# A change to a kernel

A Trainium2 kernel in raw Bass. Each change is traced through the code before it is run; then its result is given, and at the end why.

## The inputs

The reference program's inputs, by name, type and shape:

~~~text
x: float32 [1, 1024, 128]
ctx_1024: float32 [1, 6404, 128]
L0_xattn_Wq: float32 [128, 128]
L0_xattn_bq: float32 [128]
L0_xattn_Wk: float32 [128, 128]
L0_xattn_bk: float32 [128]
L0_xattn_Wv: float32 [128, 128]
L0_xattn_bv: float32 [128]
L0_xattn_Wo: float32 [128, 128]
L0_xattn_bo: float32 [128]
L0_ffn_Wg: float32 [128, 8]
L0_ffn_A: float32 [8, 128, 16]
L0_ffn_B: float32 [8, 16, 128]
L1_xattn_ptb_gamma: float32 [128]
L1_xattn_W_fused: float32 [128, 2176]
L1_xattn_W_attn_out: float32 [1024, 128]
L1_xattn_W_ff_out: float32 [512, 128]
L1_xattn_ca_gamma: float32 [128]
L1_xattn_ca_ctx_gamma: float32 [128]
L1_xattn_W_q: float32 [128, 1024]
L1_xattn_W_kv: float32 [128, 128]
L1_xattn_W_out: float32 [1024, 128]
L1_ffn_w_gate: float32 [384, 128]
L1_ffn_w_up: float32 [384, 128]
L1_ffn_w_down: float32 [128, 384]
~~~

## The kernel

This version passes the check below. Parts that the changes do not touch are left out, as marked.

~~~python
from contextlib import ExitStack
import numpy as np
import concourse.bass as bass
from concourse import mybir
F32 = mybir.dt.float32
F16 = mybir.dt.float16
BF16 = mybir.dt.bfloat16
ALU = mybir.AluOpType
ACT = mybir.ActivationFunctionType
AX = mybir.AxisListType
RMAX = bass.bass_isa.ReduceOp.max
P = 128
D = 128
T = 1024
NT = T // P
CTX = 6404
KT = -(-CTX // P)
CTXP = KT * P
HALF = 512
H = 16
HD0 = 8
HD1 = 64
# ... lines 23 to 31 left out
QMAX = 32767.0
NCH = -(-CTX // HALF)
CW = [min(HALF, CTX - c * HALF) for c in range(NCH)]
PCH = -(-CTXP // HALF)
PW = [min(HALF, CTXP - c * HALF) for c in range(PCH)]
# ... lines 37 to 42 stand in the diff
    def __init__(self, eng, sem, base=0, per=None):
        self.eng, self.sem, self.base, self.n, self.per = eng, sem, base, 0, per
    def __call__(self, ins):
        self.n += 1
        ins.then_inc(self.sem, 1)
# ... lines 48 to 50 left out
def build(nc, a, out):
    with ExitStack() as ctx:
# ... lines 53 to 57 left out
        def sem(name):
            if name not in sems:
                sems[name] = ctx.enter_context(nc.semaphore(name))
            return sems[name]
        arena_a = sb("arena_a", [P, G0 * CTXP // 2])
        arena_b = sb("arena_b", [P, H * T // 2])
        arena_c = sb("arena_c", [P, CTXP])
        arena_d = sb("arena_d", [P, 7680])
        arena_e = sb("arena_e", [P, H * HALF])
        probs = sb("probs", [P, 3, 2 * HALF])
        def view(arena, at, shape, dt=F32):
            n = int(np.prod(shape))
            words = n if dt == F32 else n // 2
            v = arena[:, at:at + words]
            if dt != F32:
                v = v.bitcast(dt)
            if len(shape) == 2:
                v = v.rearrange("p (a b) -> p a b", a=shape[0])
            if len(shape) == 3:
                v = v.rearrange("p (a b c) -> p a b c", a=shape[0], b=shape[1])
            return v
        k0 = view(arena_a, 0, [G0 * CTXP], F16)
        q0 = view(arena_b, 0, [H * T], F16)
        ctx_t = view(arena_c, 0, [CTXP])
        v0 = view(arena_d, 0, [KT, H * 9])
        o0 = view(arena_e, 0, [G0, T])
# ... lines 84 to 91 left out
        c_nat = view(arena_e, 0, [KT, D])
        c_t = view(arena_d, 0, [CTXP])
        k1 = view(arena_c, 0, [CTXP], F16)
        k2 = view(arena_c, CTXP // 2, [CTXP], F16)
        v1 = view(arena_a, H * T // 2, [KT, HD1])
        wkv_c = view(arena_e, 6528, [3 * HD1])
        q2 = view(arena_a, 0, [H * T], F16)
        q1 = view(arena_b, 0, [H * T], F16)
        o1 = view(arena_e, 0, [H, HALF])
        wq1 = view(arena_e, 0, [H, P])
        wkv_s = view(arena_e, 2048, [3 * HD1])
        wff = view(arena_e, 2240, [2 * FFI])
        wffo = view(arena_e, 3264, [FFI // P, D])
        gated = view(arena_e, 3776, [FFI // P, T])
        k1s = view(arena_d, 0, [T], F16)
        k2s = view(arena_d, T // 2, [T], F16)
        v1s = view(arena_d, T, [NT, HD1])
# ... lines 109 to 114 stand in the diff
        up = view(arena_b, 0, [3, T])
        gate = view(arena_b, 3072, [3, T])
        sig = view(arena_c, 0, [3, T])
        tmp = view(arena_c, 3072, [3, T])
        x = sb("x", [P, NT, D])
        xn = sb("xn", [P, NT, D])
        xt = sb("xt", [P, T])
        ident = sb("ident", [P, P])
        ident16 = sb("ident16", [P, P], F16)
        identb = sb("identb", [P, P], BF16)
        mask_kq = sb("mask_kq", [P, P], BF16)
        mask_qk = sb("mask_qk", [P, P], BF16)
        zeros16 = sb("zeros16", [P, P], F16)
        sel_sum = sb("sel_sum", [P, P])
        ones = sb("ones", [P, P])
        cols = sb("cols", [P, 34])
        shift_rows = sb("shift_rows", [P, 4 * P], F16)
        v_stage = sb("v_stage", [P, 3, HD1])
        mpart = sb("mpart", [P, 16])
        mx = sb("mx", [P, 16])
        mrest = sb("mrest", [P, 2, 16])
        recip = sb("recip", [P, HALF])
        stats = probs[:, 2, 0:6 * KT].rearrange("p (t s) -> p t s", s=6)
        mv = probs[:, 2, 320:320 + 2 * KT].rearrange("p (t s) -> p t s", s=2)
        sdev = probs[:, 2, 430:430 + KT]
        rstd = probs[:, 2, 490:490 + KT]
        hi_tmp = [probs[:, 0, 256 * i:256 * i + 256].bitcast(F16) for i in range(2)]
        hm_tmp = [probs[:, 0, 512 + 256 * i:768 + 256 * i].bitcast(F16) for i in range(2)]
        hn = probs[:, 0, :].rearrange("p (t d) -> p t d", t=NT)
        y_tmp = [probs[:, 1, 512 * i:512 * i + 512] for i in range(2)]
        kb0 = [cols[:, g:g + 1] for g in range(4)]
        qb0 = [cols[:, 4 + h:5 + h] for h in range(H)]
        C_QS, C_KLO, C_QLO, C_PAD0, C_ONE1, C_PAD1, C_Q1, C_GP, C_GC, C_GX = range(20, 30)
        def col(i, lo=0, hi=P):
            return cols[lo:hi, i:i + 1]
        ps_s = ps("ps_s", [P, 2, 2 * HALF])
        ps_o = ps("ps_o", [P, HALF])
# ... lines 152 to 157 stand in the diff
            return ps_t[:, :] if c % 3 == 2 else ps_m[:, 0:HALF] if c % 3 == 0 and c < NCH - 1 else ps_m[:, HALF:]
        ds = bass.ds
        block = ctx.enter_context(nc.Block())
        @block.sync
        def _(sp):
# ... lines 163 to 169 left out
            load(ones[:, :], a["ones"], "const_in")
            load(ident16[:, :], a["ident16"], "const_in")
            load(probs[:, 0, 0:2 * P], a["masks"], "masks_in")
# ... lines 173 to 181 left out
            for i in range(4):
                lo, hi = i * CTXP // 4, (i + 1) * CTXP // 4
                load(ctx_t[:, lo:hi], a["ctx_t"][:, lo:hi], "ctx_in")
# ... lines 185 to 200 left out
        def _(pe):
            def mm(o, l, r, start=True, stop=True):
                return pe.matmul(o, l, r, start=start, stop=stop, skip_group_check=True)
            def ln_transposes(name, src, nt):
                pe.wait_ge(sem(name + "_xn"), 1)
                for i in range(0, nt, 4):
                    if i >= 16:
                        pe.wait_ge(sem(name + "_t"), i // 4 - 3)
                    for t in range(i, min(i + 4, nt)):
# ... lines 210 to 218 stand in the diff
            pe.wait_ge(sem("w0_in"), 16 * 8)
            pe.wait_ge(sem("ctx_in"), 16 * 4)
            with pe.Fori(0, PCH - 1) as c:
                for g in range(G0):
                    pe.wait_ge(sem("k0_split"), 4 * c + g + 1)
                    mm(banks[g], wk0[:, g, :], ctx_t[:, ds(c * HALF, HALF)]).then_inc(sem("k0_mm"), 1)
            for g in range(G0):
                pe.wait_ge(sem("k0_split"), 4 * (PCH - 1) + g + 1)
                mm(banks[g][:, 0:PW[-1]], wk0[:, g, :], ctx_t[:, HALF * (PCH - 1):CTXP]).then_inc(sem("k0_mm"), 1)
            for i in range(PCH):
# ... lines 229 to 232 left out
                for t in range(4 * i, min(4 * i + 4, KT)):
                    o = banks[i % 4][:, (t % 4) * P:(t % 4 + 1) * P]
                    mm(o, ctx_t[:, t * P:(t + 1) * P], wv0, stop=False)
                    last = mm(o, ones[0:1, :], rows0[0:1, 0:P], start=False)
                last.then_inc(sem("v0_mm"), 1)
            pe.wait_ge(sem("v0_evac"), PCH)
            ln_transposes("ln_a0", xn, NT)
            pe.wait_ge(sem("ln_a0_t"), 2)
            for i in range(2 * H):
                if i >= 4:
                    pe.wait_ge(sem("q0_split"), i - 3)
                mm(banks[i % 4], wq0[:, i // 2, :], xt[:, (i % 2) * HALF:(i % 2 + 1) * HALF]).then_inc(sem("q0_mm"), 1)
            pe.wait_ge(sem("q0_split"), 2 * H)
            def q0_at(b):
                return (b // 2) * (4 * T) + (b % 2) * HALF
            def max_chunk0(b, n, c):
                m = 208 * b + 13 * n + c
                pe.wait_ge(sem("m0_red"), m + 2 if c in (1, NCH - 1) else m + 1)
                mm(mslot3(c)[:, 0:CW[c]], q0[:, ds(q0_at(b) + (n // 4) * T + (n % 4) * P, P)],
                   k0[:, ds((b // 2) * CTXP + c * HALF, CW[c])]).then_inc(sem("m0_mm"), 1)
            def shift0(b):
                pe.wait_ge(sem("m0_parts"), b + 1)
                for t in range(4):
                    last = mm(ps_t[:, t * P:(t + 1) * P], shift_rows[:, t * P:(t + 1) * P], ident16[:, :])
                last.then_inc(sem("m0_turned"), 1)
            def scores0(b, kt, hp):
                i = 102 * b + 2 * kt + hp
                pe.wait_ge(sem("p0_exp"), i + 1)
                for j in range(2):
                    last = mm(ps_s[:, hp, j * HALF:(j + 1) * HALF], k0[:, ds((b // 2) * CTXP + kt * P, P)],
# ... lines 263 to 309 left out
            for i in range(8):
                if i >= 4:
                    pe.wait_ge(sem("o0_norm"), i - 3)
                mm(banks[i % 4], sel_sum[:, :], o0[:, i // 2, (i % 2) * HALF:(i % 2 + 1) * HALF]).then_inc(sem("sum0_mm"), 1)
# ... lines 314 to 333 left out
            for t in range(NT):
                mm(banks[t // 4][:, (t % 4) * P:(t % 4 + 1) * P], xt[:, t * P:(t + 1) * P], moe_b).then_inc(sem("moe_out"), 1)
            pe.wait_ge(sem("x2"), 1)
            ln_transposes("ln_cx", c_nat, KT)
            pe.wait_ge(sem("ln_cx_t"), PCH)
            for i in range(PCH):
                if i >= 4:
                    pe.wait_ge(sem("k1_split"), i - 3)
                mm(banks[i % 4][:, 0:PW[i]], wkv_c[:, 0:P], c_t[:, i * HALF:i * HALF + PW[i]]).then_inc(sem("k1_mm"), 1)
            for i in range(7):
# ... lines 344 to 347 left out
                for t in range(8 * i, min(8 * i + 8, KT)):
                    last = mm(banks[i % 4][:, (t % 8) * HD1:(t % 8 + 1) * HD1], c_t[:, t * P:(t + 1) * P], wkv_c[:, P:P + HD1])
# ... lines 350 to 354 left out
            for i in range(8):
                if i >= 2:
                    pe.wait_ge(sem("ff_done"), i - 1)
                r, hf = i // 2, i % 2
                mm(banks[2 * (i % 2)], wff[:, r * P:(r + 1) * P], xt[:, hf * HALF:(hf + 1) * HALF])
                mm(banks[2 * (i % 2) + 1], wff[:, FFI + r * P:FFI + (r + 1) * P], xt[:, hf * HALF:(hf + 1) * HALF])\
                    .then_inc(sem("ff_mm"), 1)
            pe.wait_ge(sem("ff_done"), 8)
            for t in range(NT):
                for r in range(FFI // P):
                    last = mm(banks[t // 4][:, (t % 4) * P:(t % 4 + 1) * P], gated[:, r, t * P:(t + 1) * P], wffo[:, r, :],
# ... lines 366 to 368 left out
            for hf in range(2):
                mm(banks[hf], wkv_s[:, 0:P], xt[:, hf * HALF:(hf + 1) * HALF]).then_inc(sem("k1s_mm"), 1)
            for t in range(NT):
                last = mm(banks[2][:, t * HD1:(t + 1) * HD1], xt[:, t * P:(t + 1) * P], wkv_s[:, P:P + HD1])
# ... lines 373 to 375 left out
            def queries1(name):
                for i in range(2 * H):
                    if i >= 4:
                        pe.wait_ge(sem(name + "_split"), i - 3)
# ... lines 380 to 401 stand in the diff
                parts = [(P * t, HALF), (HALF, T)] if t < 4 else [(P * t, T)]
                for lo, hi in parts:
                    mm(sl[:, lo:hi], k1s[:, t * P:(t + 1) * P], q1[:, ds(h * T + lo, hi - lo)], True, False)
                for lo, hi in parts:
                    mm(sl[:, lo:hi], k2s[:, t * P:(t + 1) * P], q2[:, ds(h * T + lo, hi - lo)], False, False)
# ... lines 407 to 416 stand in the diff
                    for hf in range(2):
# ... lines 418 to 450 stand in the diff
                                  wproj[:, h, :], h == 0, h == H - 1)
                last.then_inc(sem(name), 1)
            project1("sp_mm", "s_o")
            ln_transposes("ln_ca", hn, NT)
# ... lines 455 to 457 left out
            def max_chunk1(h, r, c):
                m = 104 * h + 13 * r + c
                pe.wait_ge(sem("m1_red"), m + 2 if c == 0 else m + 1)
                mm(mslot(c)[:, 0:CW[c]], q1[:, ds(h * T + r * P, P)], k1[:, c * HALF:c * HALF + CW[c]]).then_inc(sem("m1_mm"), 1)
            def scores1(h, kt, slot, first=False):
                i = 51 * h + kt
                pe.wait_ge(sem("p1_exp"), i + 2 if first else i + 1)
                for n, (k, q) in enumerate(((k1, q1), (k2, q2))):
                    for hf in range(2):
                        last = mm(ps_s[:, slot, hf * HALF:(hf + 1) * HALF], k[:, ds(kt * P, P)],
                                  q[:, ds(h * T + hf * HALF, HALF)], n == 0, n == 1)
                last.then_inc(sem("s1_mm"), 1)
            def pv1(h, kt, slot, start, stop):
# ... lines 471 to 473 left out
                for hf in range(2):
                    last = mm(ps_o[64 * hf:64 * hf + 64, :], v_stage[:, slot, :],
                              probs[:, slot, hf * HALF:(hf + 1) * HALF], start, stop)
                last.then_inc(sem("o1_mm"), 1)
            def head_c(h, more):
                pe.wait_ge(sem("c_shifted"), 2 * h + 2)
                scores1(h, 0, 0, True)
                for u in range(3):
                    scores1(h, u + 1, (u + 1) % 2)
                    if u == 0:
                        pe.wait_ge(sem("c_o"), h + 2)
                    pv1(h, u, u, u == 0, False)
                def group(r, last_group):
                    for u in range(6):
                        kt = 3 + 6 * r + u
                        if more:
# ... lines 490 to 493 left out
                        if last_group and more and u >= 4:
                            shift1("c", h + 1, u - 4)
                        pv1(h, kt, u % 3, False, last_group and u == 5)
                with pe.Fori(0, 7) as r:
# ... lines 498 to 501 left out
                sums1("c", h, [acc_v, acc_g], more)
            with pe.Fori(0, NT) as r:
                for c in range(NCH):
                    max_chunk1(0, r, c)
            shift1("c", 0, 0)
            shift1("c", 0, 1)
            with pe.Fori(0, H - 1) as h:
                head_c(h, True)
            head_c(H - 1, False)
            project1("cp_mm", "c_o")
            pe.wait_ge(sem("qw_deq"), 1)
            for i in range(9):
                last = pe.transpose(ps_m[:, i * P:(i + 1) * P] if i < 8 else ps_t[:, 0:P], qwq[:, i // 3, i % 3, :], ident[:, :])
            last.then_inc(sem("qw_mm"), 1)
            ln_transposes("ln_f1", xn, NT)
            pe.wait_ge(sem("qx"), 1)
            pe.wait_ge(sem("qw_t"), 1)
            for w in range(2):
                for i in range(6):
# ... lines 521 to 523 left out
                    mm(banks[n % 4], qwt[:, w, i // 2, :], xt[:, (i % 2) * HALF:(i % 2 + 1) * HALF]).then_inc(sem("ug_mm"), 1)
            pe.wait_ge(sem("ug_evac"), 12)
            pe.wait_ge(sem("o_q"), 1)
            for t in range(NT):
                for c in range(3):
                    last = mm(banks[t // 4][:, (t % 4) * P:(t % 4 + 1) * P], gate[:, c, t * P:(t + 1) * P], qwt[:, 2, c, :],
                              c == 0, c == 2)
                last.then_inc(sem("down_mm"), 1)
        @block.vector
        def _(dve):
            link = Chain(dve, sem("dve_link"))
            dve.sem_inc(sem("k0_split"), 4)
            dve.sem_inc(sem("m0_red"), 3)
# ... lines 537 to 545 stand in the diff
                return t3.rearrange("p a b -> p (a b)")
            def layernorm(name, src, dst, nt):
                for t in range(nt):
                    last = dve.bn_stats(stats[:, t, :], src[:, t, :])
                link(last)
# ... lines 551 to 553 left out
                dve.tensor_scalar(sdev[:, 0:nt], mv[:, 0:nt, 1], EPS, None, ALU.add).then_inc(sem(name + "_var"), 1)
                dve.wait_ge(sem(name + "_sd"), 1)
                link(dve.reciprocal(rstd[:, 0:nt], sdev[:, 0:nt]))
                for t in range(nt):
                    last = dve.tensor_scalar(dst[:, t, :], src[:, t, :], mv[:, t, 0:1], rstd[:, t:t + 1], ALU.subtract, ALU.mult)
# ... lines 559 to 561 left out
            layernorm("ln_a0", x, xn, NT)
            dve.wait_ge(sem("masks_in"), 16)
            dve.tensor_copy(identb[:, :], ident[:, :])
            dve.tensor_copy(mask_kq[:, :], probs[:, 0, 0:P])
            link(dve.tensor_copy(mask_qk[:, :], probs[:, 0, P:2 * P]))
            dve.sem_inc(sem("masks"), 1)
            def split_k0(i, g, dst, w):
                dve.wait_ge(sem("k0_hi"), i + 1)
                dve.tensor_scalar(hm_tmp[g % 2][:, 0:w], hi_tmp[g % 2][:, 0:w], col(C_KLO), None, ALU.mult)\
                    .then_inc(sem("k0_masked"), 1)
                dve.wait_ge(sem("k0_masked"), i + 1)
                dve.scalar_tensor_tensor(out=dst, in0=banks[g][:, 0:w], scalar=kb0[g], in1=hm_tmp[g % 2][:, 0:w],
                                         op0=ALU.add, op1=ALU.subtract).then_inc(sem("k0_split"), 1)
            with dve.Fori(0, PCH - 1) as c:
                for g in range(G0):
                    split_k0(4 * c + g, g, k0[:, ds(c * HALF + g * CTXP, HALF)], HALF)
            for g in range(G0):
                at = g * CTXP + (PCH - 1) * HALF
                split_k0(4 * (PCH - 1) + g, g, k0[:, at:at + PW[-1]], PW[-1])
            dve.wait_ge(sem("k0_split"), 4 * PCH + 4)
            for g in range(G0):
                last = dve.tensor_scalar(k0[:, g * CTXP + CTX:(g + 1) * CTXP], zeros16[:, 0:CTXP - CTX], col(C_PAD0), None, ALU.add)
            last.then_inc(sem("k0_pad"), 1)
            def q0_finish(i):
                dve.wait_ge(sem("q0_hi"), i + 1)
                link(dve.tensor_scalar(hm_tmp[i % 2], hi_tmp[i % 2], col(C_QLO), None, ALU.mult))
# ... lines 588 to 599 left out
            rows8 = shift_rows[:, 0:8 * 32].rearrange("p (t r) -> p t r", r=32)
            def negated_parts(link_sem, base, ready, part, mxv, rest):
                ch = Chain(dve, sem(link_sem), base, 4)
                ch(dve.tensor_scalar(part(0), mxv, -1.0, None, ALU.mult))
                ch(dve.scalar_tensor_tensor(out=rest(0), in0=mxv, scalar=-1.0, in1=part(0), op0=ALU.mult, op1=ALU.subtract))
                ch(dve.tensor_copy(part(1), rest(0)))
                ch(dve.tensor_tensor(rest(1), rest(0), part(1), ALU.subtract))
                dve.tensor_copy(part(2), rest(1)).then_inc(sem(ready), 1)
                ch.check()
            def unit0(b, n):
                dve.wait_ge(sem("m0_unit"), 16 * b + n + 1)
                for c in range(NCH):
                    dve.wait_ge(sem("m0_mm"), 208 * b + 13 * n + c + 1)
                    dve.tensor_reduce(mpart[:, c:c + 1], mslot3(c)[:, 0:CW[c]], AX.X, ALU.max).then_inc(sem("m0_red"), 1)
                dve.wait_ge(sem("m0_red"), 208 * b + 13 * n + NCH + 3)
                dve.tensor_reduce(mx[:, ds(n, 1)], mpart[:, 0:NCH], AX.X, ALU.max).then_inc(sem("m0_unit"), 1)
            def shift_block0(b):
# ... lines 617 to 622 left out
                for j in range(4):
                    q = q0[32 * j:32 * j + 32, ds((b // 2) * (4 * T) + (b % 2) * HALF + j * T, HALF)]
                    dve.tensor_tensor(q, ps_t[32 * j:32 * j + 32, :], q, ALU.add).then_inc(sem("q0_shifted"), 1)
# ... lines 626 to 631 left out
            for i in range(8):
# ... lines 633 to 635 left out
                dve.tensor_tensor(o, o, y_tmp[i % 2], ALU.mult).then_inc(sem("o0_norm"), 1)
            dve.wait_ge(sem("proj0_mm"), 1)
            link(dve.tensor_tensor(flat(x[:, :, :]), ps_s[:, 0, :], flat(x[:, :, :]), ALU.add))
            dve.sem_inc(sem("x1"), 1)
# ... lines 640 to 665 left out
            dve.tensor_tensor(flat(xn[:, :, :]).rearrange("p (a r) -> p a r", r=R), ps_s[:, 0, :].rearrange("p (a r) -> p a r", r=R),
                              flat(ex).unsqueeze(2).broadcast_to([P, NT * E, R]), ALU.mult).then_inc(sem("moe_hw"), 1)
            dve.wait_ge(sem("moe_out"), NT)
            link(dve.tensor_tensor(flat(x[:, :, :]), ps_s[:, 0, :], flat(x[:, :, :]), ALU.add))
            dve.sem_inc(sem("x2"), 1)
            dve.wait_ge(sem("ctx1_in"), 32)
            layernorm("ln_cx", c_nat, c_nat, KT)
# ... lines 673 to 677 left out
            layernorm("ln_a1", x, xn, NT)
            dve.wait_ge(sem("ln_a1_xn"), 1)
            layernorm("ln_pb", xn, hn, NT)
            dve.wait_ge(sem("ln_pb_t"), 2)
            for i in range(8):
# ... lines 683 to 686 left out
                link(dve.tensor_scalar(e, e, 1.0, None, ALU.add))
                link(dve.reciprocal(e, e))
                link(dve.tensor_tensor(e, banks[2 * (i % 2) + 1], e, ALU.mult))
                dve.tensor_tensor(g, banks[2 * (i % 2)], e, ALU.mult).then_inc(sem("ff_done"), 1)
            dve.wait_ge(sem("ffo_mm"), 1)
            dve.tensor_tensor(flat(xn[:, :, :]), ps_s[:, 0, :], flat(xn[:, :, :]), ALU.add).then_inc(sem("y_ff"), 1)
            for i in range(2):
                dve.wait_ge(sem("k1s_hi"), i + 1)
                s = slice(i * HALF, (i + 1) * HALF)
                dve.tensor_tensor(k2s[0:64, s], banks[i][0:64, :], k1s[0:64, s], ALU.subtract).then_inc(sem("k1s_split"), 1)
            def split_queries(name):
                for i in range(2 * H):
                    dve.wait_ge(sem(name + "_hi"), i + 1)
                    lo = q1[64:128, i * HALF:(i + 1) * HALF]
                    dve.scalar_tensor_tensor(out=lo, in0=banks[i % 4][64:128, :], scalar=HD1 ** -0.5, in1=lo,
                                             op0=ALU.mult, op1=ALU.subtract).then_inc(sem(name + "_split"), 1)
            split_queries("qs")
            def shift_parts1(k, h):
                negated_parts(k + "_link", 4 * h, k + "_parts", lambda p: rows8[:, :, p], mx[:, 0:NT], lambda p: mrest[:, p, 0:NT])
            def shift_add1(k, h, r):
                dve.wait_ge(sem(k + "_turned"), 2 * h + r + 1)
                dve.tensor_scalar(q2[64:96, ds(h * T + r * HALF, HALF)], ps_t[64:96, :], col(C_Q1, 64, 96), None, ALU.add)\
                    .then_inc(sem(k + "_shifted"), 1)
            def normalise1(k, h):
                dve.wait_ge(sem(k + "_sums"), h + 2)
                dve.reciprocal(recip[:, :], ps_t[:, :]).then_inc(sem(k + "_recip"), 1)
# ... lines 713 to 749 stand in the diff
                                         halves[:, i], ALU.add)
            link(last)
            layernorm("ln_ca", xn, hn, NT)
            split_queries("qc")
            def reduce1(h, r, c):
# ... lines 755 to 757 left out
                dve.tensor_reduce(mpart[:, c:c + 1], mslot(c)[:, 0:CW[c]], AX.X, ALU.max).then_inc(sem("m1_red"), 1)
            def unit1(h, r):
                dve.wait_ge(sem("m1_red"), 104 * h + 13 * r + NCH + 2)
                dve.tensor_reduce(mx[:, ds(r, 1)], mpart[:, 0:NCH], AX.X, ALU.max).then_inc(sem("m1_unit"), 1)
            def add_v(h, n, slot=0):
                dve.wait_ge(sem("p1_exp"), 51 * h + 3 * n + 3)
                dve.wait_ge(sem("c_add_v"), 17 * h + n + 1)
                dve.tensor_tensor(acc_v, acc_v, probs[:, 0, :], ALU.add).then_inc(sem("c_add_v"), 1)
            def head_c(h, more):
                dve.wait_ge(sem("p1_exp"), 51 * h + 3)
                dve.wait_ge(sem("c_sums"), h + 1)
                dve.tensor_copy(acc_v, probs[:, 0, :]).then_inc(sem("c_add_v"), 1)
                def group(r, last_group):
                    for u in range(6):
                        if more:
# ... lines 773 to 778 left out
                        if last_group and more and u == 3:
                            dve.wait_ge(sem("m1_unit"), 8 * (h + 1) + 8 + 1)
                            shift_parts1("c", h + 1)
                            shift_add1("c", h + 1, 0)
                            shift_add1("c", h + 1, 1)
                with dve.Fori(0, 7) as r:
                    group(r, False)
                group(7, True)
                normalise1("c", h)
            with dve.Fori(0, NT) as r:
# ... lines 789 to 798 left out
            halves = x[:, :, :].rearrange("p (f i) d -> p i f d", f=2)
# ... lines 800 to 812 left out
            link(dve.tensor_tensor(wqb, wb, winv.unsqueeze(2).broadcast_to([P, NB, BLK]), ALU.mult))
            link(dve.tensor_scalar(wqb, wqb, ROUND, ROUND, ALU.add, ALU.subtract))
            link(dve.tensor_scalar(wqb, wqb, 7.0, -8.0, ALU.min, ALU.max))
            dve.tensor_tensor(wqb, wqb, wscale.unsqueeze(2).broadcast_to([P, NB, BLK]), ALU.mult).then_inc(sem("qw_deq"), 1)
            layernorm("ln_f1", x, xn, NT)
# ... lines 818 to 821 left out
            def quantise(n, z, done=None):
                dve.tensor_reduce(amax[n], z, AX.X, ALU.max, apply_absolute_value=True).then_inc(sem("q_amax"), 1)
                dve.wait_ge(sem("q_gmax"), n + 1)
                link(dve.tensor_scalar(scale[n], gmax[n], 1.0 / QMAX, 1e-12, ALU.mult, ALU.max))
                link(dve.reciprocal(inv[n], scale[n]))
                link(dve.tensor_scalar(z, z, inv[n], ROUND, ALU.mult, ALU.add))
                link(dve.tensor_scalar(z, z, ROUND, QMAX, ALU.subtract, ALU.min))
                last = dve.tensor_scalar(z, z, -QMAX - 1.0, scale[n], ALU.max, ALU.mult)
                if done:
                    last.then_inc(sem(done), 1)
# ... lines 832 to 841 left out
            link(dve.tensor_scalar(sigf, sigf, 1.0, None, ALU.add))
            link(dve.reciprocal(sigf, sigf))
            link(dve.tensor_scalar(sigf, sigf, 65536.0, ROUND, ALU.mult, ALU.add))
            link(dve.tensor_scalar(sigf, sigf, ROUND, 0.0, ALU.subtract, ALU.max))
            link(dve.tensor_scalar(sigf, sigf, 65535.0, 1.0 / 65536.0, ALU.min, ALU.mult))
            link(dve.tensor_tensor(tmpf, gatef, sigf, ALU.mult))
            quantise(3, tmpf)
            link(dve.tensor_tensor(gatef, tmpf, upf, ALU.mult))
            quantise(4, gatef, "o_q")
            for t in range(NT):
                dve.wait_ge(sem("down_mm"), 4 * (t // 4) + 4)
                dve.tensor_tensor(x[:, t, :], banks[t // 4][:, (t % 4) * P:(t % 4 + 1) * P], x[:, t, :], ALU.add)\
                    .then_inc(sem("y_out"), 1)
        @block.scalar
# ... lines 856 to 861 stand in the diff
                act.wait_ge(sem(name + "_var"), 1)
                act.activation(sdev[:, 0:nt], sdev[:, 0:nt], ACT.Sqrt).then_inc(sem(name + "_sd"), 1)
            def columns(name, dst, nt, gamma=None):
                for i in range(0, nt, 4):
                    n = min(4, nt - i) * P
                    act.wait_ge(sem(name + "_mm"), i // 4 + 1)
                    act.activation(dst[:, i * P:i * P + n], banks[i // 4 % 4][:, 0:n], ACT.Copy,
# ... lines 869 to 877 left out
            with act.Fori(0, PCH - 1) as c:
# ... lines 879 to 884 left out
            for i in range(PCH):
                act.wait_ge(sem("v0_mm"), i + 1)
                n = min(4, KT - 4 * i)
                for t in range(n):
                    last = act.activation(v0h[:, 4 * i + t, :, 0:HD0],
                                          banks[i % 4][:, t * P:(t + 1) * P].rearrange("p (h c) -> p h c", c=HD0), ACT.Copy)
                last.then_inc(sem("v0_evac"), 1)
            columns("ln_a0", xt, NT)
            for i in range(2 * H):
                act.wait_ge(sem("q0_y"), i + 1)
                act.activation(hi_tmp[i % 2], y_tmp[i % 2], ACT.Copy).then_inc(sem("q0_hi"), 1)
            act.preload_act_table(ACT.Exp)
            act.wait_ge(sem("v0_evac"), PCH)
            def exp0(b, n, u):
# ... lines 899 to 901 left out
                act.activation(v_stage[:, u, 0:36], v0[:, ds(kt, 1), ds((b // 2) * 36, 36)].rearrange("p a b -> p (a b)"),
                               ACT.Copy).then_inc(sem("v0_staged"), 1)
                for hp in range(2):
                    act.wait_ge(sem("s0_mm"), 2 * i + hp + 1)
                    act.wait_ge(sem("o0_mm"), i + 2 + hp)
                    act.activation(probs[:, (2 * u + hp) % 3, :], ps_s[:, hp, :], ACT.Exp).then_inc(sem("p0_exp"), 1)
            def block0(b, more):
# ... lines 909 to 916 left out
                act.activation(o0[:, ds(b // 2, 1), ds((b % 2) * HALF, HALF)].rearrange("p a b -> p (a b)"), ps_o[:, :], ACT.Copy)\
                    .then_inc(sem("o0_evac"), 1)
            exp0(0, 0, 0)
            with act.Fori(0, 7) as b:
# ... lines 921 to 926 left out
            act.activation(ex, ex, ACT.Exp).then_inc(sem("moe_exp"), 1)
            act.wait_ge(sem("moe_tr"), 1)
            act.activation(xt[:, :], ps_s[:, 1, :], ACT.Copy).then_inc(sem("moe_ht"), 1)
            sqrt("ln_cx", KT)
            columns("ln_cx", c_t, KT, col(C_GC))
            act.wait_ge(sem("k2_const"), 3)
            for i in range(PCH):
                act.wait_ge(sem("k1_mm"), i + 1)
                act.activation(k1[:, i * HALF:i * HALF + PW[i]], banks[i % 4][:, 0:PW[i]], ACT.Copy).then_inc(sem("k1_hi"), 1)
            for i in range(7):
                act.wait_ge(sem("v1_mm"), i + 1)
                n = min(8, KT - 8 * i)
                act.activation(v1[:, 8 * i:8 * i + n, :].rearrange("p a b -> p (a b)"), banks[i % 4][:, 0:n * HD1], ACT.Copy)\
# ... lines 940 to 943 left out
            for i in range(8):
                act.wait_ge(sem("ff_mm"), i + 1)
                if i >= 2:
                    act.wait_ge(sem("ff_done"), i - 1)
                act.activation(y_tmp[i % 2], banks[2 * (i % 2) + 1], ACT.Exp, scale=-1.0).then_inc(sem("ff_exp"), 1)
            for i in range(2):
                act.wait_ge(sem("k1s_mm"), i + 1)
                act.activation(k1s[:, i * HALF:(i + 1) * HALF], banks[i], ACT.Copy).then_inc(sem("k1s_hi"), 1)
            act.wait_ge(sem("v1s_mm"), 1)
            act.activation(v1s.rearrange("p a b -> p (a b)"), banks[2], ACT.Copy).then_inc(sem("v1s_evac"), 1)
            def hi_queries(name):
                for i in range(2 * H):
                    act.wait_ge(sem(name + "_mm"), i + 1)
                    s = slice(i * HALF, (i + 1) * HALF)
# ... lines 958 to 970 stand in the diff
            act.preload_act_table(ACT.Exp)
            ps_flat = ps_s[:, :, :].rearrange("p a b -> p (a b)")
            with act.Fori(0, H) as h:
                with act.Fori(0, KT // 3) as n:
                    for u in range(3):
                        i = 51 * h + 3 * n + u
                        act.wait_ge(sem("o1_mm"), i + 1)
                        act.activation(v_stage[:, u, :], v1[:, ds(3 * n + u, 1), :].rearrange("p a b -> p (a b)"), ACT.Copy)\
# ... lines 979 to 984 left out
                        act.activation(probs[:, u, :], ps_flat[:, ds(((n + u) % 2) * (2 * HALF), 2 * HALF)], ACT.Exp)\
                            .then_inc(sem("p1_exp"), 1)
            act.wait_ge(sem("qw_mm"), 1)
            act.activation(qwt.rearrange("p a b d -> p (a b d)")[:, 0:8 * P], ps_m[:, :], ACT.Copy)
            act.activation(qwt[:, 2, 2, :], ps_t[:, 0:P], ACT.Copy).then_inc(sem("qw_t"), 1)
            sqrt("ln_f1", NT)
            columns("ln_f1", xt, NT)
            for n in range(12):
# ... lines 993 to 995 left out
                act.activation(dst[:, i // 2, (i % 2) * HALF:(i % 2 + 1) * HALF], banks[n % 4], ACT.Copy).then_inc(sem("ug_evac"), 1)
            act.wait_ge(sem("gate_q"), 1)
            act.activation(sig.rearrange("p a b -> p (a b)"), gate.rearrange("p a b -> p (a b)"), ACT.Exp, scale=-1.0)\
                .then_inc(sem("sig_exp"), 1)
# ... lines 1000 to 1005 stand in the diff
            pool.wait_ge(sem("zeros"), 2)
            pool.memset(v0.rearrange("p a b -> p (a b)"), 1.0).then_inc(sem("v0_ones"), 1)
            pool.wait_ge(sem("v0_ones"), 1)
            pool.wait_ge(sem("const_in"), 16 * 5)
# ... lines 1010 to 1012 left out
            pool.tensor_scalar(k2[64:128, 0:CTX], k2[64:128, 0:CTX], col(C_ONE1, 64, 128), None, ALU.add)\
                .then_inc(sem("k2_const"), 1)
            pool.wait_ge(sem("k2_const"), 2)
            pool.tensor_scalar(k2[64:128, CTX:CTXP], k2[64:128, CTX:CTXP], col(C_PAD1, 64, 128), None, ALU.add)\
                .then_inc(sem("k2_const"), 1)
            pool.wait_ge(sem("k2_const"), 3)
# ... lines 1019 to 1024 stand in the diff
            pool.wait_ge(sem("k1_mm"), PCH)
            pool.wait_ge(sem("v1_mm"), 7)
            pool.memset(k2s[64:128, :], 0.0).then_inc(sem("k2s_const"), 1)
# ... lines 1028 to 1033 stand in the diff
                pool.wait_ge(sem("c_add_g"), i + 2)
                pool.tensor_tensor(acc_g, acc_g, probs[:, u, :], ALU.add).then_inc(sem("c_add_g"), 1)
            with pool.Fori(0, H) as h:
                pool.wait_ge(sem("p1_exp"), 51 * h + 2 + 3)
                pool.wait_ge(sem("c_sums"), h + 1)
                pool.tensor_tensor(acc_g, probs[:, 1, :], probs[:, 2, :], ALU.add).then_inc(sem("c_add_g"), 2)
                with pool.Fori(1, KT // 3) as n:
# ... lines 1041 to 1046 left out
def laid_out(i):
    f = {k: np.ascontiguousarray(v) for k, v in i.items()}
    z = lambda *s: np.zeros(s, np.float32)
    o = {"x": f["x"].reshape(T, D)}
# ... lines 1051 to 1053 left out
    o["ctx_t"] = np.ascontiguousarray(ctx_rows.T)
    cols = z(P, 34)
    wk, wq, wo = z(P, G0, P), z(P, H, P), z(P, G0, P)
    wkt, wqt, wot = f["L0_xattn_Wk"].T, f["L0_xattn_Wq"].T, f["L0_xattn_Wo"].T
# ... lines 1058 to 1103 left out
    def halves(w):
# ... lines 1105 to 1132 left out
~~~

## The check

Each version is built for the chip and then run in the instruction-level simulator with its race detector on. The run must end, and the outputs must be finite and agree with the reference within bounds. A version can fail by a data race, a semaphore race, a deadlock, NaN or inf, wrong values, a read of memory that it has not written, or a refusal by the build. The simulator fills memory that was never written with NaN and refuses most reads of bytes that still belong to an earlier tile.

## Change 1, to the kernel above

~~~diff
--- before.py
+++ after.py
@@ -37,6 +37,8 @@
 ROW_SHIFT0, ROW_PAD0 = 24, 27
 ROW_SHIFT1, ROW_PAD1 = 64, 67
 CHUNKS0 = [range(0, 4), range(4, 9), range(9, 13)]
+CHUNKS_S = [(t, c0, min(HALF, P * (t + 1) - c0)) for t in range(NT) for c0 in range(0, P * (t + 1), HALF)]
+STEPS_S = [range(0, 2), range(2, 4), range(4, 5), range(5, 7), range(7, 9), range(9, 11), range(11, 12), ()]
 CHUNKS1 = [range(0, 3), range(3, 5), range(5, 7), range(7, 9), range(9, 11), range(11, 13)]
 CHUNKS1_LAST = [range(0, 4), range(4, 8), range(8, 13), (), (), ()]
 class Chain:
@@ -109,6 +111,8 @@
         wproj = view(arena_d, 1536, [H, 2 * D])
         acc_v = view(arena_d, 5632, [2 * HALF])
         acc_g = view(arena_d, 6656, [2 * HALF])
+        accs = view(arena_d, 5632, [2, 2 * HALF])
+        probs_3 = view(arena_a, H * T // 2 + KT * HD1, [2 * HALF])
         qw = view(arena_a, 0, [3, 3, D])
         qwq = view(arena_a, 1152, [3, 3, D])
         qwt = view(arena_a, 2304, [3, 3, D])
@@ -152,6 +156,8 @@
         ps_m = ps("ps_m", [P, 2 * HALF])
         ps_t = ps("ps_t", [P, HALF])
         banks = [ps_s[:, i // 2, (i % 2) * HALF:(i % 2 + 1) * HALF] for i in range(4)]
+        def p_slot(t):
+            return probs_3 if t % 4 == 3 else probs[:, t % 4, :]
         def mslot(c):
             return ps_m[:, (c % 2) * HALF:(c % 2 + 1) * HALF]
         def mslot3(c):
@@ -210,9 +216,9 @@
                         last = pe.transpose(banks[i // 4 % 4][:, (t % 4) * P:(t % 4 + 1) * P], src[:, t, :], ident[:, :])
                     last.then_inc(sem(name + "_mm"), 1)
             pe.sem_inc(sem("o0_mm"), 3)
-            pe.sem_inc(sem("os_mm"), 2)
+            pe.sem_inc(sem("os_mm"), 4)
             pe.sem_inc(sem("o1_mm"), 3)
-            pe.sem_inc(sem("s_sums"), 1)
+            pe.sem_inc(sem("s_sums"), 2)
             pe.sem_inc(sem("c_sums"), 1)
             pe.wait_ge(sem("const_in"), 16 * 5)
             pe.wait_ge(sem("zeros"), 2)
@@ -380,22 +386,20 @@
                     mm(banks[i % 4], wq1[:, i // 2, :], xt[:, (i % 2) * HALF:(i % 2 + 1) * HALF]).then_inc(sem(name + "_mm"), 1)
                 pe.wait_ge(sem(name + "_split"), 2 * H)
             queries1("qs")
-            def shift1(k, h, r):
-                pe.wait_ge(sem(k + "_parts"), h + 1)
-                if r == 0:
-                    pe.wait_ge(sem(k + "_o"), h + 1)
-                else:
-                    pe.wait_ge(sem(k + "_shifted"), 2 * h + 1)
-                for t in range(4):
-                    last = mm(ps_t[64:96, t * P:(t + 1) * P], shift_rows[:, (4 * r + t) * 32:(4 * r + t) * 32 + 32], ident16[:, :])
-                last.then_inc(sem(k + "_turned"), 1)
-            def max_unit_s(h, t):
-                pe.wait_ge(sem("sm_red"), 8 * h + t + 1)
-                n = P * (t + 1)
-                for c0 in range(0, n, HALF):
-                    w = min(HALF, n - c0)
-                    mm(ps_m[:, c0:c0 + w], q1[:, ds(h * T + t * P, P)], k1s[:, c0:c0 + w], True, False)
-                mm(ps_m[:, n - P:n], identb[:, :], mask_qk[:, :], False, True).then_inc(sem("sm_mm"), 1)
+            def max_chunk_s(h, n):
+                t, c0, w = CHUNKS_S[n]
+                pe.wait_ge(sem("sm_red"), 12 * h + n + 1)
+                diagonal = c0 + w == P * (t + 1)
+                last = mm(mslot(n)[:, 0:w], q1[:, ds(h * T + t * P, P)], k1s[:, c0:c0 + w], True, not diagonal)
+                if diagonal:
+                    last = mm(mslot(n)[:, w - P:w], identb[:, :], mask_qk[:, :], False, True)
+                last.then_inc(sem("sm_mm"), 1)
+            def shift_s(h):
+                pe.wait_ge(sem("s_parts"), h + 1)
+                for t in range(NT):
+                    at = 64 + 32 * (t // 4)
+                    last = mm(ps_t[at:at + 32, (t % 4) * P:(t % 4 + 1) * P], shift_rows[:, t * 32:t * 32 + 32], ident16[:, :])
+                last.then_inc(sem("s_turned"), 1)
             def scores_s(h, t):
                 pe.wait_ge(sem("ps_exp"), 8 * h + t + 1)
                 sl = ps_s[:, t % 2, :]
@@ -407,10 +411,66 @@
                 mm(sl[:, t * P:(t + 1) * P], identb[:, :], mask_kq[:, :], False, True).then_inc(sem("ss_mm"), 1)
             def pv_s(h, t):
                 pe.wait_ge(sem("ps_exp"), 8 * h + t + 3)
-                if t < 4:
-                    mm(ps_o[0:64, P * t:HALF], v1s[:, t, :], probs[:, t % 2, P * t:HALF], t == 0, t == 3)
-                lo = max(HALF, P * t)
-                mm(ps_o[64:128, lo - HALF:HALF], v1s[:, t, :], probs[:, t % 2, lo:T], t == 0, t == 7).then_inc(sem("os_mm"), 1)
+                pr = p_slot(t).rearrange("p (i f c) -> p f i c", f=2, c=P)
+                for f in range(2):
+                    i = (t + 1 - f) // 2
+                    if i < 4:
+                        last = mm(ps_o[64 * f:64 * f + 64, i * P:HALF], v1s[:, t, :], pr[:, f, i:4], t == 0, t == 6 + f)
+                last.then_inc(sem("os_mm"), 1)
+            def sums_s(h, odd):
+                pe.wait_ge(sem("s_add"), 8 * h + 8 + 4)
+                for f in range(2):
+                    last = mm(ps_t[64 * f:64 * f + 64, :], ones[:, 0:64],
+                              accs[:, odd, :].rearrange("p (i f c) -> p f i c", f=2, c=P)[:, f], True, True)
+                last.then_inc(sem("s_sums"), 1)
+            def head_s(h, odd, first=False, maxima=True, more=True):
+                for t in range(NT):
+                    if t + 1 < NT:
+                        scores_s(h, t + 1)
+                    elif more:
+                        pe.wait_ge(sem("s_shifted"), h + 2)
+                        scores_s(h + 1, 0)
+                    if t == 0 and more:
+                        pe.wait_ge(sem("s_shifted"), h + 1)
+                        if not first:
+                            pe.wait_ge(sem("s_recip"), h)
+                        shift_s(h + 1)
+                    if maxima:
+                        for n in STEPS_S[t]:
+                            max_chunk_s(h + 2, n)
+                    if t == 0:
+                        pe.wait_ge(sem("s_evac"), h + 1)
+                    pv_s(h, t)
+                    if t == 2 and not first:
+                        pe.wait_ge(sem("s_shifted"), h + 2 if more else h + 1)
+                        sums_s(h - 1, 1 - odd)
+            pe.wait_ge(sem("k2s_const"), 2)
+            pe.wait_ge(sem("q2_zero"), 1)
+            for h in range(2):
+                for n in range(12):
+                    max_chunk_s(h, n)
+                if h == 0:
+                    shift_s(0)
+            pe.wait_ge(sem("s_shifted"), 1)
+            scores_s(0, 0)
+            head_s(0, 0, first=True)
+            with pe.Fori(0, (H - 4) // 2) as n:
+                head_s(2 * n + 1, 1)
+                head_s(2 * n + 2, 0)
+            head_s(H - 3, 1)
+            head_s(H - 2, 0, maxima=False)
+            head_s(H - 1, 1, maxima=False, more=False)
+            pe.wait_ge(sem("s_recip"), H)
+            sums_s(H - 1, 1)
+            def shift1(k, h, r):
+                pe.wait_ge(sem(k + "_parts"), h + 1)
+                if r == 0:
+                    pe.wait_ge(sem(k + "_o"), h + 1)
+                else:
+                    pe.wait_ge(sem(k + "_shifted"), 2 * h + 1)
+                for t in range(4):
+                    last = mm(ps_t[64:96, t * P:(t + 1) * P], shift_rows[:, (4 * r + t) * 32:(4 * r + t) * 32 + 32], ident16[:, :])
+                last.then_inc(sem(k + "_turned"), 1)
             def sums1(k, h, accs, more):
                 pe.wait_ge(sem(k + "_shifted"), 2 * h + 4 if more else 2 * h + 2)
                 for i, acc in enumerate(accs):
@@ -418,33 +478,8 @@
                         last = mm(ps_t[64 * hf:64 * hf + 64, :], ones[:, 0:64], acc[:, hf * HALF:(hf + 1) * HALF],
                                   i == 0, i == len(accs) - 1)
                 last.then_inc(sem(k + "_sums"), 1)
-            def head_s(h, more):
-                pe.wait_ge(sem("q2_zero"), 1)
-                pe.wait_ge(sem("s_shifted"), 2 * h + 2)
-                scores_s(h, 0)
-                for t in range(NT):
-                    if t + 1 < NT:
-                        scores_s(h, t + 1)
-                    if more:
-                        max_unit_s(h + 1, t)
-                    if t == 0:
-                        pe.wait_ge(sem("s_o"), h + 2)
-                    pv_s(h, t)
-                if more:
-                    shift1("s", h + 1, 0)
-                    shift1("s", h + 1, 1)
-                pe.wait_ge(sem("s_add"), 8 * h + 8 + 2)
-                sums1("s", h, [acc_v], more)
-            pe.wait_ge(sem("k2s_const"), 2)
-            for t in range(NT):
-                max_unit_s(0, t)
-            shift1("s", 0, 0)
-            shift1("s", 0, 1)
-            with pe.Fori(0, H - 1) as h:
-                head_s(h, True)
-            head_s(H - 1, False)
             def project1(name, done):
-                pe.wait_ge(sem(done), 16 + 2)
+                pe.wait_ge(sem(done), 16 + (2 if done == "c_o" else 1))
                 for i in range(4):
                     for h in range(H):
                         last = mm(banks[i // 2][:, (i % 2) * 2 * P:(i % 2 + 1) * 2 * P], o1[:, h, i * P:(i + 1) * P],
@@ -537,9 +572,7 @@
             dve.sem_inc(sem("m1_red"), 2)
             dve.sem_inc(sem("m0_unit"), 1)
             dve.sem_inc(sem("m1_unit"), 1)
-            dve.sem_inc(sem("sm_red"), 1)
-            dve.sem_inc(sem("s_add"), 2)
-            dve.sem_inc(sem("s_o"), 2)
+            dve.sem_inc(sem("sm_red"), 2)
             dve.sem_inc(sem("c_o"), 2)
             dve.sem_inc(sem("c_add_v"), 1)
             def flat(t3):
@@ -713,37 +746,43 @@
                 dve.wait_ge(sem(k + "_recip"), h + 1)
                 dve.tensor_tensor(o1[:, ds(h, 1), :].rearrange("p a b -> p (a b)"), ps_o[:, :], recip[:, :], ALU.mult)\
                     .then_inc(sem(k + "_o"), 1)
-            def unit_s(h, t):
-                dve.wait_ge(sem("sm_mm"), 8 * h + t + 1)
-                dve.tensor_reduce(mx[:, t:t + 1], ps_m[:, 0:P * (t + 1)], AX.X, ALU.max).then_inc(sem("sm_red"), 1)
-            def shift_s(h):
-                dve.wait_ge(sem("sm_red"), 8 * h + 8 + 1)
-                shift_parts1("s", h)
-                shift_add1("s", h, 0)
-                shift_add1("s", h, 1)
-            def head_s(h, more):
-                for t in range(NT):
-                    if more:
-                        unit_s(h + 1, t)
-                    dve.wait_ge(sem("ps_exp"), 8 * h + t + 3)
-                    if t == 0:
-                        dve.wait_ge(sem("s_sums"), h + 1)
-                        dve.tensor_copy(acc_v, probs[:, 0, :]).then_inc(sem("s_add"), 1)
-                    else:
-                        dve.wait_ge(sem("s_add"), 8 * h + t + 2)
-                        dve.tensor_tensor(acc_v[:, P * t:T], acc_v[:, P * t:T], probs[:, t % 2, P * t:T], ALU.add)\
-                            .then_inc(sem("s_add"), 1)
-                if more:
-                    shift_s(h + 1)
-                normalise1("s", h)
-            dve.wait_ge(sem("shift_zero"), 1)
-            for t in range(NT):
-                unit_s(0, t)
-            shift_s(0)
-            with dve.Fori(0, H - 1) as h:
-                head_s(h, True)
-            head_s(H - 1, False)
-            halves = xn[:, :, :].rearrange("p (f i) d -> p i f d", f=2)
+            def reduce_s(h, n):
+                t, c0, w = CHUNKS_S[n]
+                dve.wait_ge(sem("sm_mm"), 12 * h + n + 1)
+                at = t if c0 == 0 else 4 + t
+                dve.tensor_reduce(mx[:, at:at + 1], mslot(n)[:, 0:w], AX.X, ALU.max).then_inc(sem("sm_red"), 1)
+            def parts_s(h):
+                dve.wait_ge(sem("sm_red"), 12 * h + 12 + 2)
+                dve.tensor_tensor(mx[:, 4:8], mx[:, 4:8], mx[:, 8:12], ALU.max).then_inc(sem("s_unit"), 1)
+                dve.wait_ge(sem("s_unit"), h + 1)
+                negated_parts("s_link", 4 * h, "s_parts", lambda p: rows8[:, :, p], mx[:, 0:NT], lambda p: mrest[:, p, 0:NT])
+            def recip_s(h):
+                dve.wait_ge(sem("s_sums"), h + 1 + 2)
+                dve.wait_ge(sem("s_o"), h + 1)
+                dve.reciprocal(recip[:, :], ps_t[:, :]).then_inc(sem("s_recip"), 1)
+            def head_s(h, first=False, maxima=True):
+                for n in range(12):
+                    if n == 6 and not first:
+                        recip_s(h - 1)
+                    if maxima:
+                        reduce_s(h + 2, n)
+                if maxima:
+                    dve.wait_ge(sem("s_turned"), h + 2)
+                    parts_s(h + 2)
+            dve.wait_ge(sem("shift_zero"), 2)
+            for h in range(2):
+                for n in range(12):
+                    reduce_s(h, n)
+                if h:
+                    dve.wait_ge(sem("s_turned"), 1)
+                parts_s(h)
+            head_s(0, first=True)
+            with dve.Fori(1, H - 2) as h:
+                head_s(h)
+            head_s(H - 2, maxima=False)
+            head_s(H - 1, maxima=False)
+            recip_s(H - 1)
+            halves = xn[:, :, :].rearrange("p (i f) d -> p i f d", f=2)
             dve.wait_ge(sem("sp_mm"), 1)
             for i in range(4):
                 last = dve.tensor_tensor(halves[:, i], ps_s[:, 0, i * 256:(i + 1) * 256].rearrange("p (f d) -> p f d", f=2),
@@ -856,6 +895,7 @@
         def _(act):
             act.sem_inc(sem("p0_exp"), 2)
             act.sem_inc(sem("ps_exp"), 2)
+            act.sem_inc(sem("s_evac"), 1)
             act.sem_inc(sem("p1_exp"), 2)
             act.sem_inc(sem("o0_evac"), 1)
             def sqrt(name, nt):
@@ -958,13 +998,31 @@
                     act.activation(q2[0:64, s], banks[i % 4][0:64, :], ACT.Copy, scale=HD1 ** -0.5)
                     act.activation(q1[:, s], banks[i % 4], ACT.Copy, scale=HD1 ** -0.5).then_inc(sem(name + "_hi"), 1)
             hi_queries("qs")
-            with act.Fori(0, H) as h:
-                for t in range(NT):
-                    i = 8 * h + t
-                    act.wait_ge(sem("ss_mm"), i + 1)
-                    act.wait_ge(sem("os_mm"), i + 1)
-                    act.wait_ge(sem("s_add"), i + 1)
-                    act.activation(probs[:, t % 2, P * t:T], ps_s[:, t % 2, P * t:T], ACT.Exp).then_inc(sem("ps_exp"), 1)
+            def exp_s(h, t):
+                i = 8 * h + t
+                act.wait_ge(sem("ss_mm"), i + 1)
+                act.wait_ge(sem("os_mm"), i + 1)
+                act.wait_ge(sem("s_add"), i + 1)
+                act.activation(p_slot(t)[:, P * t:T], ps_s[:, t % 2, P * t:T], ACT.Exp).then_inc(sem("ps_exp"), 1)
+            def shift_copies_s(h):
+                act.wait_ge(sem("s_turned"), h + 1)
+                act.activation(q2[64:96, ds(h * T, HALF)], ps_t[64:96, :], ACT.Copy)
+                act.activation(q2[64:96, ds(h * T + HALF, HALF)], ps_t[96:128, :], ACT.Copy).then_inc(sem("s_shifted"), 1)
+            def head_s(h, more=True):
+                for t in range(1, NT):
+                    exp_s(h, t)
+                    if t == 1 and more:
+                        shift_copies_s(h + 1)
+                if more:
+                    exp_s(h + 1, 0)
+                act.wait_ge(sem("os_mm"), 8 * h + 8 + 4)
+                act.activation(o1[:, ds(h, 1), :].rearrange("p a b -> p (a b)"), ps_o[:, :], ACT.Copy).then_inc(sem("s_evac"), 1)
+            act.preload_act_table(ACT.Exp)
+            shift_copies_s(0)
+            exp_s(0, 0)
+            with act.Fori(0, H - 1) as h:
+                head_s(h)
+            head_s(H - 1, more=False)
             sqrt("ln_ca", NT)
             columns("ln_ca", xt, NT, col(C_GX))
             hi_queries("qc")
@@ -1000,6 +1058,8 @@
         @block.gpsimd
         def _(pool):
             pool.sem_inc(sem("c_add_g"), 2)
+            pool.sem_inc(sem("s_add"), 4)
+            pool.sem_inc(sem("s_o"), 1)
             pool.memset(zeros16[:, :], 0.0).then_inc(sem("zeros"), 1)
             pool.wait_ge(sem("zeros"), 1)
             pool.memset(shift_rows[:, :], 0.0).then_inc(sem("zeros"), 1)
@@ -1019,6 +1079,8 @@
             pool.wait_ge(sem("m0_turned"), 8)
             pool.memset(shift_rows[:, :], 0.0).then_inc(sem("shift_zero"), 1)
             pool.wait_ge(sem("shift_zero"), 1)
+            pool.memset(shift_rows[:, 0:8 * 32].rearrange("p (t r) -> p t r", r=32)[:, :, 3], 1.0).then_inc(sem("shift_zero"), 1)
+            pool.wait_ge(sem("shift_zero"), 2)
             pool.wait_ge(sem("o0_mm"), 51 * 8 + 3)
             pool.memset(q2[96:128, :], 0.0).then_inc(sem("q2_zero"), 1)
             pool.wait_ge(sem("q2_zero"), 1)
@@ -1028,6 +1090,32 @@
             pool.wait_ge(sem("k2s_const"), 1)
             pool.tensor_scalar(k2s[64:128, :], k2s[64:128, :], col(C_ONE1, 64, 128), None, ALU.add).then_inc(sem("k2s_const"), 1)
             pool.wait_ge(sem("k2s_const"), 2)
+            pool.wait_ge(sem("ff_done"), 8)
+            pool.memset(probs[:, 1, 0:P], 0.0).then_inc(sem("p1_zero"), 1)
+            pool.wait_ge(sem("p1_zero"), 1)
+            def normalise_s(h):
+                pool.wait_ge(sem("s_recip"), h + 1)
+                pool.wait_ge(sem("s_evac"), h + 1 + 1)
+                o = o1[:, ds(h, 1), :].rearrange("p a b -> p (a b)")
+                pool.tensor_tensor(o, o, recip[:, :], ALU.mult).then_inc(sem("s_o"), 1)
+                pool.wait_ge(sem("s_o"), h + 1 + 1)
+            def head_s(h, first=False):
+                acc = accs[:, ds(h % 2, 1), :].rearrange("p a b -> p (a b)")
+                pool.wait_ge(sem("ps_exp"), 8 * h + 1 + 3)
+                pool.wait_ge(sem("s_sums"), h + 1)
+                pool.tensor_tensor(acc, probs[:, 0, :], probs[:, 1, :], ALU.add).then_inc(sem("s_add"), 2)
+                for t in range(2, NT):
+                    pool.wait_ge(sem("ps_exp"), 8 * h + t + 3)
+                    pool.wait_ge(sem("s_add"), 8 * h + t + 4)
+                    part = accs[:, ds(h % 2, 1), P * t:T].rearrange("p a b -> p (a b)")
+                    pool.tensor_tensor(part, part, p_slot(t)[:, P * t:T], ALU.add).then_inc(sem("s_add"), 1)
+                    if t == 5 and not first:
+                        pool.wait_ge(sem("s_add"), 8 * h + t + 1 + 4)
+                        normalise_s(h - 1)
+            head_s(0, first=True)
+            with pool.Fori(1, H) as h:
+                head_s(h)
+            normalise_s(H - 1)
             def add_g(h, n, u):
                 i = 34 * h + 2 * n + u - 1
                 pool.wait_ge(sem("p1_exp"), 51 * h + 3 * n + u + 3)
~~~

### Trace

1. Hunks in order.
- Constants: `CHUNKS_S` and `STEPS_S`.
- Views: `accs` (arena_d 5632), `probs_3` (arena_a), `p_slot`.
- PE starting counts: `os_mm` 2 to 4, `s_sums` 1 to 2.
- PE functions: `max_chunk_s`, `shift_s` (ps_t partitions 64 to 127), a `pv_s` with columns split by tile parity, `sums_s`, `head_s`; `shift1` moves down; `project1` count for `s_o` becomes 17.
- DVE: `sm_red` starts at 2, `s_add` and `s_o` starts leave; `reduce_s`, `parts_s`, `recip_s`, `head_s`; `halves` is reordered.
- ACT: `s_evac` starts at 1; four-slot `exp_s`, `shift_copies_s`, evacuation of ps_o into o1.
- Pool: `s_add` starts at 4, `s_o` at 1; a memset of shift_rows column 3, a zero of `probs[:, 1, 0:P]`, `normalise_s`, and accumulation into `accs`.

2. `CHUNKS_S`: t = 0 to 3 give one chunk each, t = 4 to 7 give two each, so 12. `STEPS_S` covers 0 to 11. `max_chunk_s` waits `sm_red >= 12*h + n + 1` with a start of 2, so chunk n-2 has been reduced before `mslot(n)` is reused. 12 is even, so parity holds across heads. `reduce_s` puts second chunks in mx columns 8 to 11, and `parts_s` folds them into 4 to 7 after `sm_red >= 12h+14`, which is all 12 of head h. This closes.

3. Space: KT = 51, so `probs_3` starts at 8192 + 3264 = 11456 words and ends at 12480, inside arena_a's 13056. q2 ends at 8192 and v1 at 11456, so it overlaps neither. `accs` ends at 7680, arena_d's exact size. Views on lines 84 to 91 are left out, so nothing is claimed about them.

4. Do the probability reads touch unwritten columns? `exp_s` writes `[:, P*t:T]`. In `pv_s`, t = 1, f = 0 gives i = 1 (tiles 2, 4, 6), and f = 1 gives i = 0 (tiles 1, 3, 5, 7). At t = 7, f = 0 gives i = 4 and is skipped; f = 1 gives i = 3, tile 7. All tiles read are at or above t. Stop falls at t = 6 for f = 0 and 7 for f = 1. The pool's first add reads all of slot 1; columns 0 to 127 come from `pool.memset(probs[:, 1, 0:P], 0.0)`, after `ff_done` 8, and later exps at t = 1 and 5 start at 128 or beyond. Closed by that memset.

5. Slot reuse: `exp_s` waits `os_mm >= i+1` and `s_add >= i+1`, both starting at 4, so use i-4 has finished. The first pool add raises `s_add` by 2, then six adds raise it by 1: 8 per head. At i = 4 the need is 5 and the first add gives 6. No stall here.

6. `shift_s` writes 32 rows at partition 64 or 96; the Trainium skill's TensorE page allows output starts 0, 32, 64 and 96. ACT then copies each quadrant to q2[64:96]. Column 3 holds 1.0, standing in for C_Q1 on the self path. The cross path's `shift_add1` still adds C_Q1 on top; the host values are left out, so what row 67 holds there is not settled.

7. ps_t is shared by `shift_s`, `sums_s` and `recip_s`. The order on PE in `head_s(h)` is: at t = 0, `if not first: pe.wait_ge(sem("s_recip"), h)` and then `shift_s(h + 1)`; at t = 2, `sums_s(h - 1, 1 - odd)`. Can the wait at t = 0 be met before the sums at t = 2 are issued?

The only printed increment of `s_recip` in the self path is in `recip_s(h)`, behind `dve.wait_ge(sem("s_sums"), h + 1 + 2)`. `s_sums` starts at 2 and gains 1 for each `sums_s`. So `recip_s(0)` needs `s_sums >= 3`, which needs `sums_s(0)`.

Head 0 (`first=True`): no wait on `s_recip`, no sums. It passes: `s_shifted` 1, then `shift_s(1)` after `s_parts` 2, and at t = 7 `s_shifted` 2 and `scores_s(1, 0)`.

Head 1, called as `head_s(2 * n + 1, 1)` with n = 0: at t = 0, `scores_s(1, 1)` waits `ps_exp >= 10`, start 2 plus eight exps, met. `s_shifted >= 2` is met. Then `s_recip >= 1`. No `sums_s` has been issued so far: `s_sums` = 2 and `s_recip` = 0. `sums_s(0)` stands at t = 2 of this same head, behind the wait on the same queue.

8. Could `s_recip` start at 1? The starting counts printed for PE, DVE, ACT and Pool do not name it. The passing code's `normalise1` follows its reciprocal with `dve.wait_ge(sem(k + "_recip"), h + 1)`; a start of 1 would let that wait pass before the reciprocal, against the passing version. The new pool wait `s_recip >= h + 1` for `recip_s(h)` also assumes a start of 0. The start is therefore 0.

9. The other engines then stop. DVE in head 1 waits in `reduce_s(3, 0)` for `sm_mm >= 37`, but chunk 0 of head 3 is issued after PE's blocked wait; `recip_s(0)` at n = 6 lies further on. ACT and Pool wait for scores and exps that PE does not issue. The cycle is PE `s_recip`, DVE `s_sums`, PE `sums_s`.

The tail has the same shape: `pe.wait_ge(sem("s_recip"), H)` stands before `sums_s(H - 1, 1)`, while only H - 1 reciprocals can precede it. Both PE waits ask for one more than their place in the order allows.

10. Remaining places. ps_o: `s_evac >= h + 1`, start 1, holds head h's first pv until head h-1 is copied out. Rows8: `parts_s(h + 2)` follows `s_turned >= h + 2`, so the reader of `shift_s(h + 1)` is done. `halves` as `(i f)` matches the parity layout of o1. No conflict shows in head 0 before the stall.

11. Weighing: the wait on `s_recip` in head 1 cannot be met on any schedule, and head 0 shows no earlier fault. The forecast is a hang in the simulator once PE reaches t = 0 of head 1, all engines waiting. The cross path's row 67 would be later and does not decide the case.

Verdict before the run: it deadlocks (chance of passing: 4 in 100).

### Result

The version deadlocked.

~~~text
DeadlockException: Deadlock detected!
simulate(): machine quiescent with 6 timeline(s) still parked — deadlock:
  Core 0: DVE waits for PE, PE waits for DVE.
  The program has branches, so an instruction said to be still to come may never run.
  Core 0: DVE is stuck at I-4770 (TensorReduce, kernel.py:753): sm_mm (Sem174) is 36 and must be >= 37. PE I-1801 (Matmult, kernel.py:209) would add 1, but comes 12 instructions after I-1779, where PE is stuck; 35 more instructions would add to it.
  Core 0: PE is stuck at I-1779 (RegisterAlu, just before kernel.py:209): s_recip (Sem181) is 0 and must be >= 1. DVE I-4793 (Reciprocal, kernel.py:762) would add 1, but comes 12 instructions after I-4770, where DVE is stuck; 3 more instructions would add to it.
  Core 0: ACT is stuck at I-7049 (FusedRegOps, just before kernel.py:1009): s_turned (Sem176) is 2 and must be >= 3. PE I-1788 (Matmult, kernel.py:209) would add 1, but comes 8 instructions after I-1779, where PE is stuck; 3 more instructions would add to it.
  Core 0: SP is stuck at I-82 (DMACopy, kernel.py:172): sp_mm (Sem110) is 0 and must be >= 1. PE I-2630 (Matmult, kernel.py:209) would add 1, but comes 499 instructions after I-1779, where PE is stuck.
  Core 0: PL is stuck at I-6692 (RegisterAlu, just before kernel.py:1111): ps_exp (Sem178) is 12 and must be >= 13. ACT I-6248 (Activation, kernel.py:1006) adds 1 on each pass of its loop, and ACT is stuck in that loop at I-7049; 14 more instructions would add to it.
~~~

## Trying a fix

Steps 7 and 9 found it: PE is stuck with `s_recip` at 0, needing 1, before `sums_s(0)`; DVE waits for `sm_mm` 37. The last sums already issued belong to head h - 2, so the counts must be h - 1 and, at the tail, H - 1.

~~~diff
--- before.py
+++ after.py
@@ -434,5 +434,5 @@
                         pe.wait_ge(sem("s_shifted"), h + 1)
                         if not first:
-                            pe.wait_ge(sem("s_recip"), h)
+                            pe.wait_ge(sem("s_recip"), h - 1)
                         shift_s(h + 1)
                     if maxima:
@@ -461,5 +461,5 @@
             head_s(H - 2, 0, maxima=False)
             head_s(H - 1, 1, maxima=False, more=False)
-            pe.wait_ge(sem("s_recip"), H)
+            pe.wait_ge(sem("s_recip"), H - 1)
             sums_s(H - 1, 1)
             def shift1(k, h, r):
~~~

Head 1 now waits for 0 and reaches `sums_s(0)`; each later head still waits for the reciprocal of the last sums written to `ps_t`, and the tail waits for `recip_s(H - 2)`. The counts of `s_sums`, `s_add`, `s_o` and `s_evac` close over all heads. The remaining risk is what heads 1 to 15 hid: `probs_3` against left-out views, and row 67 in the cross path, where a doubled pad term is likely harmless. Chance of passing: 82 in 100.

The patched version passed the check.

The run confirms that the lowered waits let heads 1 to 15 and the tail finish; it was not run on a chip. It does not test either hunk alone. The patch cures the fault and gives up no overlap. The forecast's "each later head still waits" is false for head 15: `more=False` skips that wait, and `sums_s(14)` is ordered through `s_add` behind `normalise_s(13)`. What it says of row 67 guessed at left-out lines.

## Why change 1 failed

The rule comes from the code: a wait earlier on a queue cannot depend on an instruction later on that queue. Before the change, `shift1("s", h + 1, 0)` waited for `s_o >= h + 2`, whose start of 2 left it depending only on sums already issued. A chip would hang too, since each engine runs one instruction stream and the semaphore cycle is in the program; not run.

The trace in hindsight. The forecast was right. Step 7 decided it, with step 8 placing the start of `s_recip` at 0.

Step 9 is false in "ACT and Pool wait for scores and exps that PE does not issue". ACT had finished two exps of head 1 (`ps_exp` 12 = 2 + 8 + 2) and was stuck in `shift_copies_s(2)` on `s_turned`, 2 against 3. Pool lacked the exp at t = 2, which ACT had not reached.

The tail fault in step 9 holds: at most 15 reciprocals against 16. The patched version asks for 15 there. Step 6's doubt about row 67 rested on left-out lines; the deadlock does not reach it, and the pass settles it only for the simulator.

To carry over. When a change moves a producer later on a queue than a wait fed through another engine, count the semaphore for the first trip and the last: its start plus the increments that need nothing behind the wait must reach the value asked for.
